# Re-staggered software pipeline of the attention phase: score and probability work split into per-group stages, attention outputs moved to other score banks, lags and semaphore counts rebased

A Trainium2 kernel in raw Bass, reviewed for correctness before it was run.

## The reference

~~~python
import numpy as np
import jax
import jax.numpy as jnp
def _softmax(x, axis=-1):
    return jax.nn.softmax(x, axis=axis)
def _gelu(x):
    return jax.nn.gelu(x, approximate=True)
def _silu(x):
    return jax.nn.silu(x)
def _sigmoid(x):
    return jax.nn.sigmoid(x)
def _layernorm(x, axis=-1, eps=1e-05):
    m = jnp.mean(x, axis=axis, keepdims=True)
    v = jnp.var(x, axis=axis, keepdims=True)
    return (x - m) / jnp.sqrt(v + eps)
def _scatter_add(tgt, idx, src, axis=0):
    return tgt.at[idx].add(src)
def _segment_sum(src, seg, n):
    return jax.ops.segment_sum(src, seg, n)
kernel_name = 'mk_xattn_ffn_d1_seqx_r4_2069c9'
def setup_inputs(seed: int=0):
    np.random.seed(seed)
    _w = jnp.asarray
    def _rec_inputs():
        import jax
        import jax.numpy as jnp
        _rk = jax.random.key(seed)
        x = 7.22e-05 + 1 * jax.random.normal(jax.random.fold_in(_rk, 1), (32, 128, 512), jnp.float32)
        _lenS = 128 - jax.random.randint(jax.random.fold_in(_rk, 7), (32,), 0, max(1, 128 // 4) + 1, jnp.int32)
        _lenS2 = 128 - jax.random.randint(jax.random.fold_in(_rk, 8), (32,), 0, max(1, 128 // 4) + 1, jnp.int32)
        _ctx_2048P = jax.random.normal(jax.random.fold_in(_rk, 11), (32, 16, 512), jnp.float32)
        _ctx_2048c = jax.random.dirichlet(jax.random.fold_in(_rk, 511), 0.3 * jnp.ones((16,), jnp.float32), (32, 128))
        _ctx_2048t = jnp.einsum('bsk,bkd->bsd', _ctx_2048c, _ctx_2048P)
        _ctx_2048t = _ctx_2048t * jax.lax.rsqrt(jnp.mean(jnp.square(_ctx_2048t)) + 1e-12) * 0.953939
        ctx_2048 = 4.13588e-05 + 0.999923 * (_ctx_2048t + 0.3 * jax.random.normal(jax.random.fold_in(_rk, 611), (32, 128, 512), jnp.float32))
        return (x, ctx_2048)
    x, ctx_2048 = _rec_inputs()
    def _L0_xattn_setup():
        import math
        import jax, jax.numpy as jnp
        import numpy as np
        HEADS = 16
        MASKED_BIAS = -10000.0
        def _mha(q, k, v):
            B, Sq, D = q.shape
            Sk = k.shape[-2]
            hd = D // HEADS
            qh = q.reshape(B, Sq, HEADS, hd).transpose(0, 2, 1, 3)
            kh = k.reshape(B, Sk, HEADS, hd).transpose(0, 2, 1, 3)
            vh = v.reshape(B, Sk, HEADS, hd).transpose(0, 2, 1, 3)
            scores = jnp.einsum('bhqd,bhkd->bhqk', qh, kh) / math.sqrt(hd)
            qi = jnp.arange(Sq)[:, None] + (Sk - Sq)
            ki = jnp.arange(Sk)[None, :]
            causal = ki <= qi
            scores = jnp.where(causal[None, None], scores, jnp.asarray(MASKED_BIAS, scores.dtype))
            attn = jax.nn.softmax(scores, axis=-1)
            out = jnp.einsum('bhqk,bhkd->bhqd', attn, vh)
            return out.transpose(0, 2, 1, 3).reshape(B, Sq, D)
        key = jax.random.key(seed)
        kq, kk, kv = jax.random.split(key, 3)
        B, S, D = (4, 256, 512)
        q = jax.random.normal(kq, (B, S, D), dtype=jnp.float32)
        k = jax.random.normal(kk, (B, S, D), dtype=jnp.float32)
        v = jax.random.normal(kv, (B, S, D), dtype=jnp.float32)
        return {'q': q, 'k': k, 'v': v}
    _L0_xattn_all = _L0_xattn_setup()
    _L0_xattn_in = {k: v for k, v in _L0_xattn_all.items() if k in ()}
    del _L0_xattn_all
    def _L0_ffn_setup():
        import jax, jax.numpy as jnp
        import numpy as np
        BLOCK = 32
        SCALE_EMAX = 127.0
        def _quantize_elem(x, ebits, mfrac, max_norm):
            ax = jnp.abs(x)
            priv = jnp.floor(jnp.log2(jnp.where(ax == 0, 1.0, ax)))
            min_exp = float(-2 ** (ebits - 1) + 2)
            priv = jnp.maximum(priv, min_exp)
            scale = jnp.exp2(priv - mfrac)
            q = jnp.round(x / scale) * scale
            return jnp.clip(q, -max_norm, max_norm)
        def _quantize_mx(x, ebits, mfrac, emax_elem, max_norm):
            shp = x.shape
            xb = x.reshape(shp[:-1] + (shp[-1] // BLOCK, BLOCK))
            amax = jnp.max(jnp.abs(xb), axis=-1, keepdims=True)
            sexp = jnp.floor(jnp.log2(jnp.where(amax == 0, 1.0, amax))) - emax_elem
            sexp = jnp.clip(sexp, -SCALE_EMAX, SCALE_EMAX)
            scale = jnp.exp2(sexp)
            q = _quantize_elem(xb / scale, ebits, mfrac, max_norm) * scale
            return q.reshape(shp)
        def _q_act(x):
            return _quantize_mx(x, 2, 3.0, 2.0, 7.5)
        def _q_w(w):
            return _quantize_mx(w, 2, 1.0, 2.0, 6.0)
        def _mx_linear(x, w):
            return jnp.einsum('bsh,oh->bso', _q_act(x), _q_w(w))
        key = jax.random.key(seed)
        k1, k2, k3, k4 = jax.random.split(key, 4)
        B, S, H, I = (1, 1024, 512, 2048)
        x = jax.random.normal(k1, (B, S, H), dtype=jnp.float32)
        w_gate = jax.random.normal(k2, (I, H), dtype=jnp.float32) * 0.02
        w_up = jax.random.normal(k3, (I, H), dtype=jnp.float32) * 0.02
        w_down = jax.random.normal(k4, (H, I), dtype=jnp.float32) * 0.02
        return {'x': x, 'w_gate': w_gate, 'w_up': w_up, 'w_down': w_down}
    _L0_ffn_all = _L0_ffn_setup()
    _L0_ffn_in = {k: v for k, v in _L0_ffn_all.items() if k in ('w_gate', 'w_up', 'w_down')}
    del _L0_ffn_all
    return {'x': x, 'ctx_2048': ctx_2048, 'L0_ffn_w_gate': _L0_ffn_in['w_gate'], 'L0_ffn_w_up': _L0_ffn_in['w_up'], 'L0_ffn_w_down': _L0_ffn_in['w_down']}
def reference(x, ctx_2048, L0_ffn_w_gate, L0_ffn_w_up, L0_ffn_w_down):
    import jax
    import jax.numpy as jnp
    def _L0_xattn_ref(q, k, v):
        import math
        import jax, jax.numpy as jnp
        import numpy as np
        HEADS = 16
        MASKED_BIAS = -10000.0
        def _mha(q, k, v):
            B, Sq, D = q.shape
            Sk = k.shape[-2]
            hd = D // HEADS
            qh = q.reshape(B, Sq, HEADS, hd).transpose(0, 2, 1, 3)
            kh = k.reshape(B, Sk, HEADS, hd).transpose(0, 2, 1, 3)
            vh = v.reshape(B, Sk, HEADS, hd).transpose(0, 2, 1, 3)
            scores = jnp.einsum('bhqd,bhkd->bhqk', qh, kh) / math.sqrt(hd)
            qi = jnp.arange(Sq)[:, None] + (Sk - Sq)
            ki = jnp.arange(Sk)[None, :]
            causal = ki <= qi
            scores = jnp.where(causal[None, None], scores, jnp.asarray(MASKED_BIAS, scores.dtype))
            attn = jax.nn.softmax(scores, axis=-1)
            out = jnp.einsum('bhqk,bhkd->bhqd', attn, vh)
            return out.transpose(0, 2, 1, 3).reshape(B, Sq, D)
        return _mha(q, k, v)
    def _L0_ffn_ref(x, w_gate, w_up, w_down):
        import jax, jax.numpy as jnp
        import numpy as np
        BLOCK = 32
        SCALE_EMAX = 127.0
        def _quantize_elem(x, ebits, mfrac, max_norm):
            ax = jnp.abs(x)
            priv = jnp.floor(jnp.log2(jnp.where(ax == 0, 1.0, ax)))
            min_exp = float(-2 ** (ebits - 1) + 2)
            priv = jnp.maximum(priv, min_exp)
            scale = jnp.exp2(priv - mfrac)
            q = jnp.round(x / scale) * scale
            return jnp.clip(q, -max_norm, max_norm)
        def _quantize_mx(x, ebits, mfrac, emax_elem, max_norm):
            shp = x.shape
            xb = x.reshape(shp[:-1] + (shp[-1] // BLOCK, BLOCK))
            amax = jnp.max(jnp.abs(xb), axis=-1, keepdims=True)
            sexp = jnp.floor(jnp.log2(jnp.where(amax == 0, 1.0, amax))) - emax_elem
            sexp = jnp.clip(sexp, -SCALE_EMAX, SCALE_EMAX)
            scale = jnp.exp2(sexp)
            q = _quantize_elem(xb / scale, ebits, mfrac, max_norm) * scale
            return q.reshape(shp)
        def _q_act(x):
            return _quantize_mx(x, 2, 3.0, 2.0, 7.5)
        def _q_w(w):
            return _quantize_mx(w, 2, 1.0, 2.0, 6.0)
        def _mx_linear(x, w):
            return jnp.einsum('bsh,oh->bso', _q_act(x), _q_w(w))
        gate = _mx_linear(x, w_gate)
        up = _mx_linear(x, w_up)
        inter = jax.nn.silu(gate) * up
        return _mx_linear(inter, w_down)
    x = x + _L0_xattn_ref(_layernorm(x, axis=-1), ctx_2048, ctx_2048)
    x = x + _L0_ffn_ref(_layernorm(x, axis=-1), L0_ffn_w_gate, L0_ffn_w_up, L0_ffn_w_down)
    return x
_drawn_inputs = setup_inputs
def setup_inputs(seed=0):
    import zlib
    import numpy as np
    out = dict(_drawn_inputs(seed))
    spreads = {}
    factors = {}
    for name, (base, spread) in spreads.items():
        noise = np.random.default_rng([zlib.crc32(name.encode()), seed]).standard_normal(out[name].shape)
        drawn = base * np.exp(spread * noise) if base else spread * noise
        out[name] = jnp.asarray(drawn.astype(out[name].dtype))
    for name, factor in factors.items():
        out[name] = (out[name] * factor).astype(out[name].dtype)
    return out
~~~

## The kernel before

This version passed the check below.

Parts that the change does not touch are left out, as marked.

~~~python
from contextlib import ExitStack
import numpy as np
import concourse.bass as bass
from concourse import mybir
F32 = mybir.dt.float32
BF16 = mybir.dt.bfloat16
F16 = mybir.dt.float16
FP8 = mybir.dt.float8e4
I32 = mybir.dt.int32
ALU = mybir.AluOpType
ACT = mybir.ActivationFunctionType
AX = mybir.AxisListType.X
P = 128
TILES = 32
D = 512
HEADS = 16
HD = D // HEADS
I = 2048
EPS = 1e-5
MASKED = -10000.0
BLOCK = 32
NB = D // BLOCK
NK = D // P
CH = I // D
HG = 4
GROUPS = HEADS // HG
HV = HD + 1
HA = 12
KINDS = 3
EXP_FIELD = 0x7F800000
INV_BITS = float(250 << 23)
ACT_MAX = 7.5 / 64
W_MAX = 6.0 / 64
W_MIN_POW = 1.0 / 64
W_MAGIC = 1.5 * 2 ** 22
def blocks_last(ap):
    return ap.rearrange("p (j b) -> p j b", b=NB)
def build(nc, x, ctx_in, w_gate, w_up, w_down, identity, out):
    x_rows = x.rearrange("b s d -> (b s) d")
    ctx_rows = ctx_in.rearrange("b s d -> (b s) d")
    out_rows = out.rearrange("b s d -> (b s) d")
    with ExitStack() as whole:
        def tensors(stack):
            def sb(name, shape, dt):
                return stack.enter_context(nc.sbuf_tensor(name, shape, dt))
            def ps(name, shape, dt):
                return stack.enter_context(nc.psum_tensor(name, shape, dt))
            def sem(name):
                return stack.enter_context(nc.semaphore(name))
# ... lines 50 to 62 left out
class Tile:
    def __init__(self, pair, parity):
        self.pair, self.parity = pair, parity
        self.n = pair * 2 + parity
    def back(self, lag):
        parity = (self.parity - lag) % 2
        return Tile(self.pair - (lag - self.parity + parity) // 2, parity)
def pipeline(eng, stages):
    last = max(lag for lag, _ in stages)
    peeled = last // 2 + 1
    def step(pair, parity, whole):
        for lag, stage in stages:
            tile = Tile(pair, parity).back(lag)
            if whole or 0 <= tile.n < TILES:
                stage(tile)
    for pair in range(peeled):
        step(pair, 0, False)
        step(pair, 1, False)
    with eng.Fori(peeled, TILES // 2) as pair:
        step(pair, 0, True)
        step(pair, 1, True)
    for t in range(TILES, TILES + last):
        step(t // 2, t % 2, False)
def wait(eng, sem, n):
    if isinstance(n, int) and n <= 0:
        return
    eng.wait_ge(sem, n)
def settled(eng, passed):
    eng.sem_inc(passed, 1)
def capped(n, top):
    return min(n, top) if isinstance(n, int) else n
def at_tile(buffer, tile):
    return buffer[:, tile.n, :]
def attention_phase(nc, tensors, x_rows, ctx_rows, w_gate, w_up, w_down, identity,
                    x1, hT, gateT, upT, downT, ident, identb, passed):
    with ExitStack() as stack:
        sb, ps, sem = tensors(stack)
        ctx = sb("ctx", [P, 2, D], F32)
        v1 = sb("v1", [P, 2, HEADS, HV], BF16)
        v23 = sb("v23", [P, 2, 2, D], BF16)
        vrest = sb("vrest", [P, D], F32)
# ... lines 104 to 126 left out
        hq = sb("hq", [P, 2, D], BF16)
        wraw = sb("wraw", [P, KINDS, D], F32)
        wamax = sb("wamax", [P, KINDS * NB], F32)
        wpow = sb("wpow", [P, KINDS * NB], I32)
        winv = sb("winv", [P, KINDS * NB], I32)
        wfac = sb("wfac", [P, KINDS * NB], BF16)
        wy = sb("wy", [P, KINDS, D], F32)
        wM = sb("wM", [P, KINDS, D], BF16)
        wq = sb("wq", [P, KINDS, D], BF16)
        s_ps = ps("s_ps", [P, HG, GROUPS, P], F32)
        turn = ps("turn", [P, 2, D], F32)
        turnh = ps("turnh", [P, 2 * D], BF16)[:, 0:D]
        turnw = ps("turnw", [P, 2 * D], BF16)[:, 0:D]
        banks = s_ps[:, :, :, :].rearrange("p r g k -> p r (g k)")
        o_a = banks[:, 0, 0:HA * HV].rearrange("p (h e) -> p h e", e=HV)
        o_b = banks[:, 1, 0:(HEADS - HA) * HV].rearrange("p (h e) -> p h e", e=HV)
        ident_in = sem("ident_in")
        identb_ready = sem("identb_ready")
        half_ready = sem("half_ready")
        x_in = [sem(f"x_in{u}") for u in range(2)]
        ctx_in = [sem(f"ctx_in{u}") for u in range(2)]
        w_in = sem("w_in")
        ln_steps = sem("ln_steps")
        rstd_steps = sem("rstd_steps")
        ones_ready = sem("ones_ready")
        v1_ready = sem("v1_ready")
        vrest_ready = sem("vrest_ready")
        v2_ready = sem("v2_ready")
        v3_ready = sem("v3_ready")
        turned = sem("turned")
        qk_copied = sem("qk_copied")
        p1_ready = sem("p1_ready")
# ... lines 159 to 172 left out
        th_free = sem("th_free")
        tw_ready = sem("tw_ready")
        tw_free = sem("tw_free")
        ws_steps = sem("ws_steps")
        wy_ready = sem("wy_ready")
        wM_steps = sem("wM_steps")
        wr_steps = sem("wr_steps")
        wq_steps = sem("wq_steps")
        X1 = 5
        X1_O_READ = 4
        def wait_after(eng, sem, tile, back, n):
            if not (isinstance(tile.n, int) and tile.n < back):
                eng.wait_ge(sem, (tile.n - back) * GROUPS + n)
        def turn_q(tile):
            return capped(tile.n * 2, TILES * 2) + after_probs(tile.n - 1)
        def after_probs(n):
            return 0 if isinstance(n, int) and n < 0 else n * GROUPS
        def turn_p(tile, g):
            return capped((tile.n + 2) * 2, TILES * 2) + tile.n * GROUPS + g
        block = stack.enter_context(nc.Block())
        @block.sync
        def _(sp):
            gate_v = w_gate.rearrange("(m b r j) d -> m r j b d", m=CH, b=NB, r=NK)
            up_v = w_up.rearrange("(m b r j) d -> m r j b d", m=CH, b=NB, r=NK)
            down_v = w_down.rearrange("(o p) (m d) -> o m p d", p=P, d=D)
            sp.dma_start(ident[:, :], identity).then_inc(ident_in, 16)
            def load_x(tile):
                wait(sp, ln_steps, (tile.n - 1) * 3)
                settled(sp, passed)
                sp.dma_start(x1[:, tile.n, :], x_rows[bass.ds(tile.n * P, P), :]
                             ).then_inc(x_in[tile.parity], 16)
            def load_ctx(tile):
                u = tile.parity
                wait(sp, qk_copied, (tile.n - 1) * 2)
                settled(sp, passed)
                wait(sp, vrest_ready, tile.n - 1)
                settled(sp, passed)
                sp.dma_start(ctx[:, u, :], ctx_rows[bass.ds(tile.n * P, P), :]
                             ).then_inc(ctx_in[u], 16)
            def load_weights(tile):
                if tile.parity:
                    return
                wait(sp, wM_steps, tile.pair * 2)
                settled(sp, passed)
                i = tile.pair
                if isinstance(i, int):
                    at = (slice(i // NK, i // NK + 1), slice(i % NK, i % NK + 1))
                else:
                    at = (bass.ds(i // NK, 1), bass.ds(i % NK, 1))
                for k, view in enumerate((gate_v, up_v)):
                    sp.dma_start(wraw[:, k, :],
                                 view[at].rearrange("m r j b d -> (m r j) b d")).then_inc(w_in, 16)
                sp.dma_start(wraw[:, 2, :], down_v[at].rearrange("o m p d -> (o m p) d")
                             ).then_inc(w_in, 16)
            pipeline(sp, [(0, load_x), (1, load_ctx), (0, load_weights)])
        @block.tensor
        def _(pe):
            pe.wait_ge(ident_in, 16)
            pe.wait_ge(identb_ready, 1)
            def turn_hidden(tile):
                pe.wait_ge(hq_steps, tile.n * 2 + 2)
                wait(pe, th_free, tile.n)
                for k in range(NK):
                    mm = nc.tensor.transpose(turnh[:, k * P:(k + 1) * P],
                                             hq[:, tile.parity, k * P:(k + 1) * P], identb[:, :])
                mm.then_inc(th_ready, 1)
            def turn_weights(tile):
                if tile.parity:
                    return
                pe.wait_ge(wq_steps, tile.pair * 2 + 2)
                for kind in range(KINDS):
                    wait(pe, tw_free, tile.pair * KINDS + kind)
                    for k in range(NK):
                        mm = nc.tensor.transpose(turnw[:, k * P:(k + 1) * P],
                                                 wq[:, kind, k * P:(k + 1) * P], identb[:, :])
                    mm.then_inc(tw_ready, 1)
            def turn_qk(tile):
                u = tile.parity
                pe.wait_ge(ln_steps, tile.n * 3 + 3)
                wait(pe, qk_copied, tile.n * 2 - 1)
                wait_after(pe, p2_ready, tile, 2, 3)
                for g in range(GROUPS):
                    mm = nc.tensor.transpose(turn[:, 0, g * P:(g + 1) * P],
                                             qn[:, g * P:(g + 1) * P], ident[:, :])
                mm.then_inc(turned, 1)
                pe.wait_ge(ctx_in[u], (tile.pair + 1) * 16)
                wait(pe, qk_copied, tile.n * 2)
                wait_after(pe, p2_ready, tile, 2, 4)
                for g in range(GROUPS):
                    mm = nc.tensor.transpose(turn[:, 1, g * P:(g + 1) * P],
                                             ctx[:, u, g * P:(g + 1) * P], ident[:, :])
                mm.then_inc(turned, 1)
            def score(tile):
                pe.wait_ge(qk_copied, (tile.n + 1) * 2)
                wait(pe, s_copied, tile.n * HG)
                if not (isinstance(tile.n, int) and tile.n < 2):
                    pe.wait_ge(x1_steps, (tile.n - 2) * X1 + X1_O_READ)
                for g in range(GROUPS):
                    for r in range(HG):
                        rows = slice(r * HD, (r + 1) * HD)
                        mm = nc.tensor.matmul(s_ps[:, r, g, :], qT[rows, g, :], kT[rows, g, :],
                                              start=True, stop=True)
                mm.then_inc(s_ready, 1)
            def turn_probs_and_weigh(tile):
                u = tile.parity
                def turn_group(g):
                    pe.wait_ge(probs_ready, tile.n * HG + g + 1)
                    if g < 2:
                        pe.wait_ge(qk_copied, capped((tile.n + 1) * 2 + g + 1, TILES * 2))
                    else:
                        pe.wait_ge(p2_ready, tile.n * GROUPS + g - 1)
                    for r in range(HG):
                        mm = nc.tensor.transpose(turn[:, g % 2, r * P:(r + 1) * P],
                                                 probs[:, u, g * HG + r, :], ident[:, :])
                    mm.then_inc(turned, 1)
                def weigh_group(g):
                    if g == 0:
                        pe.wait_ge(v3_ready, tile.n + 1)
                        pe.wait_ge(ones_ready, 1)
                        wait(pe, x1_steps, (tile.n - 1) * X1 + X1_O_READ)
                    bank = (g * HG) // HA
                    pe.wait_ge(s_copied, capped((tile.n + 1) * HG + bank + 1, TILES * HG))
                    pe.wait_ge(p2_ready, tile.n * GROUPS + g + 1)
                    for r in range(HG):
                        n, head = g * HG + r, r * HG + g
                        cols = slice(head * HD, (head + 1) * HD)
                        o = o_a[:, n, :] if n < HA else o_b[:, n - HA, :]
                        for part, p in enumerate((p1T, p2T)):
                            p = p[:, g % 2, r, :]
                            nc.tensor.matmul(o, p, v1[:, u, head, :], start=(part == 0), stop=False)
                            nc.tensor.matmul(o[:, 0:HD], p, v23[:, u, 0, cols],
                                             start=False, stop=False)
                            mm = nc.tensor.matmul(o[:, 0:HD], p, v23[:, u, 1, cols],
                                                  start=False, stop=(part == 1))
                    mm.then_inc(pv_done, 1)
                turn_group(0)
                for g in range(GROUPS):
                    if g + 1 < GROUPS:
                        turn_group(g + 1)
                    weigh_group(g)
            pipeline(pe, [(3, turn_probs_and_weigh), (1, turn_qk), (3, turn_weights),
                          (5, turn_hidden), (1, score)])
        @block.scalar
        def _(act):
            act.wait_ge(ident_in, 16)
            nc.scalar.activation(identb[:, :], ident[:, :], ACT.Copy).then_inc(identb_ready, 1)
            def copy_hidden(tile):
                act.wait_ge(th_ready, tile.n + 1)
                nc.scalar.activation(hT[:, tile.n, :], turnh, ACT.Copy).then_inc(th_free, 1)
            def copy_weights(tile):
                if tile.parity:
                    return
                i = tile.pair
                for kind in range(KINDS):
                    act.wait_ge(tw_ready, i * KINDS + kind + 1)
                    if kind < 2:
                        to = (gateT, upT)[kind][:, :, bass.ds(i * P, P)]
                    else:
                        to = downT[:, bass.ds(i % NK * NK, NK), bass.ds(i // NK * P, P)]
                    nc.scalar.activation(to, turnw.rearrange("p (k c) -> p k c", k=NK),
                                         ACT.Copy).then_inc(tw_free, 1)
            def copy_qk(tile):
                wait(act, s_ready, tile.n)
                act.wait_ge(turned, turn_q(tile) + 1)
                nc.scalar.activation(qT[:, :, :].rearrange("p g c -> p (g c)"), turn[:, 0, :],
                                     ACT.Copy).then_inc(qk_copied, 1)
                act.wait_ge(turned, turn_q(tile) + 2)
                nc.scalar.activation(kT[:, :, :].rearrange("p g c -> p (g c)"), turn[:, 1, :],
                                     ACT.Copy).then_inc(qk_copied, 1)
            def copy_scores(tile, g):
                if g == 0:
                    wait(act, pv_done, (tile.n - 1) * GROUPS)
                    act.wait_ge(s_ready, tile.n + 1)
                nc.scalar.activation(probs[:, tile.parity, g * HG:(g + 1) * HG, :],
                                     s_ps[:, g, :, :], ACT.Copy).then_inc(s_copied, 1)
            def first_part(tile, g):
                act.wait_ge(turned, turn_p(tile, g) + 1)
                wait(act, pv_done, tile.n * GROUPS + g - 1)
                nc.scalar.activation(p1T[:, g % 2, :, :].rearrange("p r c -> p (r c)"),
                                     turn[:, g % 2, :], ACT.Copy).then_inc(p1_ready, 1)
            def split_values(tile):
                u = tile.parity
                act.wait_ge(ctx_in[u], (tile.pair + 1) * 16)
                wait(act, pv_done, (tile.n - 1) * GROUPS)
                nc.scalar.activation(v1[:, u, :, 0:HD],
                                     ctx[:, u, :].rearrange("p (h e) -> p h e", e=HD), ACT.Copy
                                     ).then_inc(v1_ready, 1)
            def split_values_again(tile):
                act.wait_ge(vrest_ready, tile.n + 1)
                nc.scalar.activation(v23[:, tile.parity, 0, :], vrest[:, :], ACT.Copy
                                     ).then_inc(v2_ready, 1)
            def exponentials(tile):
                u = tile.parity
                for g in range(HG):
                    act.wait_ge(smax_ready, tile.n * HG + g + 1)
                    for n in range(g * HG, (g + 1) * HG):
                        s = probs[:, u, n, :]
                        last = nc.scalar.activation(s, s, ACT.Exp, bias=smax[:, u, n:n + 1])
                    last.then_inc(probs_ready, 1)
            def scores_group(g):
                return 2, lambda t: copy_scores(t, g)
            def probs_group(g):
                return 3, lambda t: first_part(t, g)
            pipeline(act, [scores_group(0), probs_group(0), scores_group(1), probs_group(1),
                           scores_group(2), scores_group(3), (2, split_values), probs_group(2),
                           probs_group(3), (1, copy_qk), (3, copy_weights), (5, copy_hidden),
                           (2, exponentials), (2, split_values_again)])
        @block.gpsimd
        def _(pool):
            nc.gpsimd.memset(minus_half[:, :], -0.5).then_inc(half_ready, 1)
            nc.gpsimd.memset(v1[:, :, :, HD:HV], 1.0).then_inc(ones_ready, 1)
            pool.wait_ge(half_ready, 1)
            def value_rest(tile):
                u = tile.parity
                pool.wait_ge(v1_ready, tile.n + 1)
                wait(pool, v3_ready, tile.n)
                nc.gpsimd.tensor_tensor(vrest[:, :].rearrange("p (h e) -> p h e", e=HD),
                                        ctx[:, u, :].rearrange("p (h e) -> p h e", e=HD),
                                        v1[:, u, :, 0:HD], ALU.subtract).then_inc(vrest_ready, 1)
            def third_part(tile):
                u = tile.parity
                pool.wait_ge(v2_ready, tile.n + 1)
                nc.gpsimd.tensor_tensor(v23[:, u, 1, :], vrest[:, :], v23[:, u, 0, :],
                                        ALU.subtract).then_inc(v3_ready, 1)
            def inverse_root(tile):
                u = tile.parity
                pool.wait_ge(ln_steps, tile.n * 3 + 2)
# ... lines 400 to 404 left out
                nc.gpsimd.tensor_tensor(rstd[:, u, 1:2], rstd[:, u, 0:1], minus_half[:, :],
                                        ALU.pow).then_inc(rstd_steps, 1)
            def inverse_root2(tile):
                u = tile.parity
                pool.wait_ge(ln2_steps, tile.n * 3 + 2)
# ... lines 410 to 414 left out
                nc.gpsimd.tensor_tensor(rstd2[:, u, 1:2], rstd2[:, u, 0:1], minus_half[:, :],
                                        ALU.pow).then_inc(rstd2_steps, 1)
            def mask(tile):
                for g in range(GROUPS):
                    pool.wait_ge(s_copied, tile.n * GROUPS + g + 1)
                    settled(pool, passed)
                    s = probs[:, tile.parity, g * HG:(g + 1) * HG, :]
                    nc.gpsimd.affine_select(out=s, in_=s, compare_op=ALU.is_ge, fill=MASKED, base=0,
                                            pattern=[[0, HG], [-1, P]],
                                            channel_multiplier=1).then_inc(s_masked, 1)
            def round_hidden(tile):
                pool.wait_ge(q_steps, tile.n * 4 + 4)
                wait(pool, hq_steps, tile.n * 2 - 1)
                settled(pool, passed)
                nc.gpsimd.tensor_tensor(blocks_last(z8[:, :]), blocks_last(h[:, :]),
                                        inv[:, :].bitcast(F32).unsqueeze(1).to_broadcast([P, BLOCK, NB]),
                                        ALU.mult, saturate=False).then_inc(z_ready, 1)
            def normalise_weights(tile):
                if tile.parity:
                    return
# ... lines 435 to 442 left out
                last.then_inc(wy_ready, 1)
            def round_weights(tile):
                if tile.parity:
                    return
                pool.wait_ge(wM_steps, tile.pair * 2 + 2)
                settled(pool, passed)
                nc.gpsimd.tensor_tensor(wy[:, :, :], wM[:, :, :], wy[:, :, :],
                                        ALU.subtract).then_inc(wr_steps, 1)
            def round_weights_back(tile):
                if tile.parity:
                    return
                pool.wait_ge(wr_steps, tile.pair * 2 + 1)
                wait(pool, tw_ready, tile.pair * KINDS)
                settled(pool, passed)
                nc.gpsimd.tensor_tensor(wq[:, :, :], wM[:, :, :], wy[:, :, :],
                                        ALU.subtract).then_inc(wr_steps, 1)
            pipeline(pool, [(2, mask), (4, round_hidden), (2, value_rest), (2, round_weights),
                            (2, round_weights_back), (1, normalise_weights),
                            (3, inverse_root2), (0, inverse_root),
                            (2, third_part)])
        @block.vector
        def _(dve):
            def statistics(tile):
                u = tile.parity
                dve.wait_ge(x_in[u], (tile.pair + 1) * 16)
                settled(dve, passed)
                nc.vector.bn_stats(stats[:, :], x1[:, tile.n, :]).then_inc(ln_steps, 1)
                dve.wait_ge(ln_steps, tile.n * 3 + 1)
                settled(dve, passed)
                nc.vector.bn_aggr(mv[:, u, :], stats[:, :]).then_inc(ln_steps, 1)
            def normalise(tile):
                u = tile.parity
                dve.wait_ge(rstd_steps, tile.n * 2 + 2)
                wait(dve, qk_copied, tile.n * 2 - 1)
                nc.vector.tensor_scalar(qn[:, :], x1[:, tile.n, :], mv[:, u, 0:1],
                                        rstd[:, u, 1:2], ALU.subtract, ALU.mult
                                        ).then_inc(ln_steps, 1)
            def second_part(tile, g):
                dve.wait_ge(p1_ready, tile.n * GROUPS + g + 1)
                nc.vector.tensor_tensor(p2T[:, g % 2, :, :].rearrange("p r c -> p (r c)"),
                                        turn[:, g % 2, :],
                                        p1T[:, g % 2, :, :].rearrange("p r c -> p (r c)"),
                                        ALU.subtract).then_inc(p2_ready, 1)
            def maxima(tile, g):
                u = tile.parity
                dve.wait_ge(s_masked, tile.n * HG + g + 1)
                nc.vector.tensor_reduce(smax[:, u, g * HG:(g + 1) * HG],
                                        probs[:, u, g * HG:(g + 1) * HG, :], AX, ALU.max,
                                        negate=True).then_inc(smax_ready, 1)
            def residual(tile):
                base = tile.n * X1
                full, rest = HA // GROUPS, HG - HA // GROUPS
                dve.wait_ge(pv_done, (tile.n + 1) * GROUPS)
                wait(dve, x1_steps, base)
                wait(dve, z_ready, tile.n)
                nc.vector.reciprocal(rsum[:, 0:HA], o_a[:, :, HD]).then_inc(x1_steps, 1)
                nc.vector.reciprocal(rsum[:, HA:], o_b[:, :, HD]).then_inc(x1_steps, 1)
                dve.wait_ge(x1_steps, base + 2)
                by_place = attn.rearrange("p (g r) e -> p r g e", r=HG)
                nc.vector.tensor_tensor(by_place[:, 0:full],
                                        o_a[:, :, 0:HD].rearrange("p (r g) e -> p r g e", g=GROUPS),
                                        rsum[:, 0:HA].rearrange("p (r g) -> p r g", g=GROUPS)
                                        .unsqueeze(3).to_broadcast([P, full, GROUPS, HD]),
                                        ALU.mult).then_inc(x1_steps, 1)
                nc.vector.tensor_tensor(by_place[:, full:],
                                        o_b[:, :, 0:HD].rearrange("p (r g) e -> p r g e", g=GROUPS),
                                        rsum[:, HA:].rearrange("p (r g) -> p r g", g=GROUPS)
                                        .unsqueeze(3).to_broadcast([P, rest, GROUPS, HD]),
                                        ALU.mult).then_inc(x1_steps, 1)
                dve.wait_ge(x1_steps, base + 4)
                nc.vector.tensor_tensor(x1[:, tile.n, :], x1[:, tile.n, :],
                                        h[:, :],
                                        ALU.add).then_inc(x1_steps, 1)
                dve.wait_ge(x1_steps, base + 5)
                settled(dve, passed)
                nc.vector.bn_stats(stats2[:, :], x1[:, tile.n, :]).then_inc(ln2_steps, 1)
# ... lines 519 to 521 left out
            def block_factors(values, a, pw, iv, f, sem, base):
# ... lines 523 to 529 left out
                nc.vector.tensor_scalar(f, pw.bitcast(F32), 16.0, None, ALU.mult).then_inc(sem, 1)
            def hidden(tile):
                u = tile.parity
                dve.wait_ge(rstd2_steps, tile.n * 2 + 2)
# ... lines 534 to 540 left out
                block_factors(h[:, :].rearrange("p (j b) -> p b j", b=NB), amax[:, :], powr[:, :],
                              inv[:, :], fac[:, :], q_steps, tile.n * 4)
            def finish_hidden(tile):
                u = tile.parity
                dve.wait_ge(z_ready, tile.n + 1)
# ... lines 546 to 550 left out
                nc.vector.tensor_tensor(blocks_last(hq[:, u, :]), blocks_last(zb[:, :]),
                                        fac[:, :].unsqueeze(1).to_broadcast([P, BLOCK, NB]),
                                        ALU.mult).then_inc(hq_steps, 1)
            def weight_factors(tile):
                if tile.parity:
                    return
                dve.wait_ge(w_in, (tile.pair + 1) * 16 * KINDS)
                wait(dve, wy_ready, tile.pair)
                wait(dve, wq_steps, tile.pair * 2)
                block_factors(wraw[:, :, :].rearrange("p k (b j) -> p (k b) j", j=BLOCK),
                              wamax[:, :], wpow[:, :], winv[:, :], wfac[:, :], ws_steps,
                              tile.pair * 4)
            def weight_steps(tile):
                if tile.parity:
                    return
# ... lines 566 to 570 left out
                nc.vector.tensor_scalar(wM[:, :, :], wraw[:, :, :], W_MIN_POW, W_MAGIC,
                                        ALU.max, ALU.mult).then_inc(wM_steps, 1)
            def finish_weights(tile):
                if tile.parity:
                    return
                dve.wait_ge(wr_steps, tile.pair * 2 + 2)
                nc.vector.tensor_scalar(wq[:, :, :], wq[:, :, :], W_MAX, -W_MAX,
                                        ALU.min, ALU.max).then_inc(wq_steps, 1)
                dve.wait_ge(wq_steps, tile.pair * 2 + 1)
                for k in range(KINDS):
                    w = wq[:, k, :].rearrange("p (j b) -> p j b", b=NB)
                    f = wfac[:, k * NB:(k + 1) * NB]
                    last = nc.vector.tensor_tensor(
                        w, w, f.unsqueeze(1).to_broadcast([P, BLOCK, NB]), ALU.mult)
                last.then_inc(wq_steps, 1)
            def probs_group(g):
                return 3, lambda t: second_part(t, g)
            def maxima_group(g):
                return 2, lambda t: maxima(t, g)
            pipeline(dve, [probs_group(0), probs_group(1), (4, hidden), maxima_group(0),
                           probs_group(2), maxima_group(1), probs_group(3), maxima_group(2),
                           maxima_group(3), (1, normalise), (3, residual), (0, statistics),
                           (4, finish_hidden), (1, weight_steps), (2, finish_weights),
                           (0, weight_factors)])
def ffn_phase(nc, tensors, out_rows, x1, hT, gateT, upT, downT, identb, passed):
    with ExitStack() as stack:
        sb, ps, sem = tensors(stack)
        hTs = sb("hTs", [P, 2, NK, P], BF16)
        sg = sb("sg", [P, 2, D], F32)
        inter = sb("inter", [P, 2, D], F32)
        amax = sb("famax", [P, 2, NB], F32)
        powr = sb("fpowr", [P, 2, NB], I32)
        inv = sb("finv", [P, 2, NB], I32)
        fac = sb("ffac", [P, 2, NB], BF16)
        z8 = sb("fz8", [P, 2, D], FP8)
        zb = sb("fzb", [P, 2, D], BF16)
# ... lines 607 to 630 left out
        def _(pe):
            def products(tile, m):
# ... lines 633 to 637 left out
                for w, to in ((gateT, g_ps), (upT, u_ps)):
                    for k in range(NK):
                        mm = nc.tensor.matmul(to[:, s, :], hTs[:, tile.parity, k, :],
                                              w[:, k, cols], start=(k == 0), stop=(k == NK - 1))
                    mm.then_inc(gu_ready, 1)
            def turn_chunk(tile, m):
                c, s = chunk(tile, m), m % 2
                pe.wait_ge(iq_steps, c * 2 + 2)
                wait(pe, iT_ready, c - 1)
                for k in range(NK):
                    mm = nc.tensor.transpose(t_ps[:, s, k * P:(k + 1) * P],
                                             iq[:, s, k * P:(k + 1) * P], identb[:, :])
                mm.then_inc(t_ready, 1)
            def down(tile, m):
                if m == 0:
# ... lines 653 to 659 left out
                if m == CH - 1:
                    mm.then_inc(y_ready, 1)
            pipeline(pe, [(0, lambda t: products(t, 0)), (1, lambda t: turn_chunk(t, 2)),
                          (1, lambda t: down(t, 0)),
# ... lines 664 to 669 left out
        @block.scalar
        def _(act):
            def place_hidden(tile):
                wait(act, gu_ready, chunk(tile, 0) * 2 - CH * 2)
                nc.scalar.activation(hTs[:, tile.parity, :, :].rearrange("p k c -> p (k c)"),
                                     hT[:, tile.n, :], ACT.Copy).then_inc(h_ready, 1)
            def silu(tile, m):
                c, s = chunk(tile, m), m % 2
                act.wait_ge(gu_ready, c * 2 + 1)
                wait(act, inter_ready, c - 1)
                nc.scalar.activation(sg[:, s, :], g_ps[:, s, :], ACT.Silu).then_inc(silu_ready, 1)
            def factor(tile, m):
                c, s = chunk(tile, m), m % 2
                act.wait_ge(f_steps, c * 3 + 2)
                wait(act, iq_steps, c * 2 - 2)
                nc.scalar.activation(fac[:, s, :], powr[:, s, :].bitcast(F32), ACT.Copy,
                                     scale=16.0).then_inc(fac_ready, 1)
            def copy_chunk(tile, m):
                c, s = chunk(tile, m), m % 2
                act.wait_ge(t_ready, c + 1)
                if m == 0:
                    wait(act, y_ready, tile.n - 1)
                nc.scalar.activation(iT[:, tile.parity, m, :], t_ps[:, s, 0:D], ACT.Copy
                                     ).then_inc(iT_ready, 1)
# ... lines 694 to 703 left out
        def _(pool):
            def round_chunk(tile, m):
# ... lines 706 to 709 left out
                nc.gpsimd.tensor_tensor(blocks_last(z8[:, s, :]), blocks_last(inter[:, s, :]),
                                        inv[:, s, :].bitcast(F32).unsqueeze(1).to_broadcast(
                                            [P, BLOCK, NB]), ALU.mult, saturate=False).then_inc(z_ready, 1)
            pipeline(pool, [(0, lambda t, m=m: round_chunk(t, m)) for m in range(CH)])
        @block.vector
        def _(dve):
            def multiply(tile, m):
# ... lines 717 to 726 left out
                nc.vector.tensor_reduce(a, inter[:, s, :].rearrange("p (j b) -> p b j", b=NB), AX,
                                        ALU.max, apply_absolute_value=True).then_inc(f_steps, 1)
                dve.wait_ge(f_steps, base + 1)
                nc.vector.tensor_scalar(pw, a.bitcast(I32), EXP_FIELD, None, ALU.bitwise_and
# ... lines 731 to 757 left out
        @block.sync
        def _(sp):
            def store(tile):
                u = tile.parity
                sp.wait_ge(out_ready, tile.n + 1)
                settled(sp, passed)
                sp.dma_start(out_rows[bass.ds(tile.n * P, P), :], y[:, u, :]
                             ).then_inc(out_done[u], 16)
            pipeline(sp, [(0, store)])
            for u in range(2):
                sp.wait_ge(out_done[u], 16 * TILES // 2)
def kernel(x, ctx_2048, L0_ffn_w_gate, L0_ffn_w_up, L0_ffn_w_down):
    import concourse.bacc as bacc
# ... lines 771 to 773 left out
    for name, a in (("x", x), ("ctx", ctx_2048), ("w_gate", L0_ffn_w_gate), ("w_up", L0_ffn_w_up),
# ... lines 775 to 777 left out
        args.append(nc.dram_tensor(f"{name}_dram", a.shape, mybir.dt.from_np(a.dtype),
                                   kind="ExternalInput").ap())
    args.append(nc.dram_tensor("out_dram", (TILES, P, D), F32, kind="ExternalOutput").ap())
# ... lines 781 to 784 left out
~~~

## The change

The attention phase is rescheduled so that PE can alternate score banks, probability transposes, value products and weight transposes instead of running each as one long block. The Q/K copies move one step later, and everything downstream of the scores moves with them. The value accumulators go to score banks 2 and 3, so that banks 0 and 1 can take the next tile's scores while the previous tile's outputs are still live. The wait values on `turned`, `qk_copied`, `p2_ready` and `s_copied` are recomputed for the new order.

~~~diff
--- before.py
+++ after.py
@@ -25,8 +25,9 @@
 HG = 4
 GROUPS = HEADS // HG
 HV = HD + 1
 HA = 12
+O_BANK = 2
 KINDS = 3
 EXP_FIELD = 0x7F800000
 INV_BITS = float(250 << 23)
 ACT_MAX = 7.5 / 64
@@ -82,8 +83,10 @@
         step(pair, 0, True)
         step(pair, 1, True)
     for t in range(TILES, TILES + last):
         step(t // 2, t % 2, False)
+def at(lag, stage, *which):
+    return lag, lambda tile: stage(tile, *which)
 def wait(eng, sem, n):
     if isinstance(n, int) and n <= 0:
         return
     eng.wait_ge(sem, n)
@@ -137,10 +140,10 @@
         turn = ps("turn", [P, 2, D], F32)
         turnh = ps("turnh", [P, 2 * D], BF16)[:, 0:D]
         turnw = ps("turnw", [P, 2 * D], BF16)[:, 0:D]
         banks = s_ps[:, :, :, :].rearrange("p r g k -> p r (g k)")
-        o_a = banks[:, 0, 0:HA * HV].rearrange("p (h e) -> p h e", e=HV)
-        o_b = banks[:, 1, 0:(HEADS - HA) * HV].rearrange("p (h e) -> p h e", e=HV)
+        o_a = banks[:, O_BANK, 0:HA * HV].rearrange("p (h e) -> p h e", e=HV)
+        o_b = banks[:, O_BANK + 1, 0:(HEADS - HA) * HV].rearrange("p (h e) -> p h e", e=HV)
         ident_in = sem("ident_in")
         identb_ready = sem("identb_ready")
         half_ready = sem("half_ready")
         x_in = [sem(f"x_in{u}") for u in range(2)]
@@ -183,13 +186,13 @@
         def wait_after(eng, sem, tile, back, n):
             if not (isinstance(tile.n, int) and tile.n < back):
                 eng.wait_ge(sem, (tile.n - back) * GROUPS + n)
         def turn_q(tile):
-            return capped(tile.n * 2, TILES * 2) + after_probs(tile.n - 1)
+            return tile.n * 2 + after_probs(tile.n - 2)
         def after_probs(n):
             return 0 if isinstance(n, int) and n < 0 else n * GROUPS
         def turn_p(tile, g):
-            return capped((tile.n + 2) * 2, TILES * 2) + tile.n * GROUPS + g
+            return capped((tile.n + 3) * 2, TILES * 2) + tile.n * GROUPS + g
         block = stack.enter_context(nc.Block())
         @block.sync
         def _(sp):
             gate_v = w_gate.rearrange("(m b r j) d -> m r j b d", m=CH, b=NB, r=NK)
@@ -223,9 +226,9 @@
                     sp.dma_start(wraw[:, k, :],
                                  view[at].rearrange("m r j b d -> (m r j) b d")).then_inc(w_in, 16)
                 sp.dma_start(wraw[:, 2, :], down_v[at].rearrange("o m p d -> (o m p) d")
                              ).then_inc(w_in, 16)
-            pipeline(sp, [(0, load_x), (1, load_ctx), (0, load_weights)])
+            pipeline(sp, [(0, load_x), (0, load_weights), (1, load_ctx)])
         @block.tensor
         def _(pe):
             pe.wait_ge(ident_in, 16)
             pe.wait_ge(identb_ready, 1)
@@ -235,103 +238,100 @@
                 for k in range(NK):
                     mm = nc.tensor.transpose(turnh[:, k * P:(k + 1) * P],
                                              hq[:, tile.parity, k * P:(k + 1) * P], identb[:, :])
                 mm.then_inc(th_ready, 1)
-            def turn_weights(tile):
+            def turn_weights(tile, kind):
                 if tile.parity:
                     return
                 pe.wait_ge(wq_steps, tile.pair * 2 + 2)
-                for kind in range(KINDS):
-                    wait(pe, tw_free, tile.pair * KINDS + kind)
-                    for k in range(NK):
-                        mm = nc.tensor.transpose(turnw[:, k * P:(k + 1) * P],
-                                                 wq[:, kind, k * P:(k + 1) * P], identb[:, :])
-                    mm.then_inc(tw_ready, 1)
+                wait(pe, tw_free, tile.pair * KINDS + kind)
+                for k in range(NK):
+                    mm = nc.tensor.transpose(turnw[:, k * P:(k + 1) * P],
+                                             wq[:, kind, k * P:(k + 1) * P], identb[:, :])
+                mm.then_inc(tw_ready, 1)
             def turn_qk(tile):
                 u = tile.parity
                 pe.wait_ge(ln_steps, tile.n * 3 + 3)
                 wait(pe, qk_copied, tile.n * 2 - 1)
-                wait_after(pe, p2_ready, tile, 2, 3)
+                wait_after(pe, p2_ready, tile, 3, 3)
                 for g in range(GROUPS):
                     mm = nc.tensor.transpose(turn[:, 0, g * P:(g + 1) * P],
                                              qn[:, g * P:(g + 1) * P], ident[:, :])
                 mm.then_inc(turned, 1)
                 pe.wait_ge(ctx_in[u], (tile.pair + 1) * 16)
                 wait(pe, qk_copied, tile.n * 2)
-                wait_after(pe, p2_ready, tile, 2, 4)
+                wait_after(pe, p2_ready, tile, 3, 4)
                 for g in range(GROUPS):
                     mm = nc.tensor.transpose(turn[:, 1, g * P:(g + 1) * P],
                                              ctx[:, u, g * P:(g + 1) * P], ident[:, :])
                 mm.then_inc(turned, 1)
-            def score(tile):
-                pe.wait_ge(qk_copied, (tile.n + 1) * 2)
-                wait(pe, s_copied, tile.n * HG)
-                if not (isinstance(tile.n, int) and tile.n < 2):
+            def score(tile, r):
+                if r == 0:
+                    pe.wait_ge(qk_copied, (tile.n + 1) * 2)
+                wait_after(pe, s_copied, tile, 1, r + 1)
+                if r == O_BANK and not (isinstance(tile.n, int) and tile.n < 2):
                     pe.wait_ge(x1_steps, (tile.n - 2) * X1 + X1_O_READ)
+                rows = slice(r * HD, (r + 1) * HD)
                 for g in range(GROUPS):
-                    for r in range(HG):
-                        rows = slice(r * HD, (r + 1) * HD)
-                        mm = nc.tensor.matmul(s_ps[:, r, g, :], qT[rows, g, :], kT[rows, g, :],
-                                              start=True, stop=True)
-                mm.then_inc(s_ready, 1)
-            def turn_probs_and_weigh(tile):
-                u = tile.parity
-                def turn_group(g):
-                    pe.wait_ge(probs_ready, tile.n * HG + g + 1)
-                    if g < 2:
-                        pe.wait_ge(qk_copied, capped((tile.n + 1) * 2 + g + 1, TILES * 2))
-                    else:
-                        pe.wait_ge(p2_ready, tile.n * GROUPS + g - 1)
-                    for r in range(HG):
-                        mm = nc.tensor.transpose(turn[:, g % 2, r * P:(r + 1) * P],
-                                                 probs[:, u, g * HG + r, :], ident[:, :])
-                    mm.then_inc(turned, 1)
-                def weigh_group(g):
-                    if g == 0:
-                        pe.wait_ge(v3_ready, tile.n + 1)
-                        pe.wait_ge(ones_ready, 1)
-                        wait(pe, x1_steps, (tile.n - 1) * X1 + X1_O_READ)
-                    bank = (g * HG) // HA
-                    pe.wait_ge(s_copied, capped((tile.n + 1) * HG + bank + 1, TILES * HG))
-                    pe.wait_ge(p2_ready, tile.n * GROUPS + g + 1)
-                    for r in range(HG):
-                        n, head = g * HG + r, r * HG + g
-                        cols = slice(head * HD, (head + 1) * HD)
-                        o = o_a[:, n, :] if n < HA else o_b[:, n - HA, :]
-                        for part, p in enumerate((p1T, p2T)):
-                            p = p[:, g % 2, r, :]
-                            nc.tensor.matmul(o, p, v1[:, u, head, :], start=(part == 0), stop=False)
-                            nc.tensor.matmul(o[:, 0:HD], p, v23[:, u, 0, cols],
-                                             start=False, stop=False)
-                            mm = nc.tensor.matmul(o[:, 0:HD], p, v23[:, u, 1, cols],
-                                                  start=False, stop=(part == 1))
-                    mm.then_inc(pv_done, 1)
-                turn_group(0)
-                for g in range(GROUPS):
-                    if g + 1 < GROUPS:
-                        turn_group(g + 1)
-                    weigh_group(g)
-            pipeline(pe, [(3, turn_probs_and_weigh), (1, turn_qk), (3, turn_weights),
-                          (5, turn_hidden), (1, score)])
+                    mm = nc.tensor.matmul(s_ps[:, r, g, :], qT[rows, g, :], kT[rows, g, :],
+                                          start=True, stop=True)
+                if r == HG - 1:
+                    mm.then_inc(s_ready, 1)
+            def turn_probs(tile, g):
+                pe.wait_ge(probs_ready, tile.n * HG + g + 1)
+                if g < 2:
+                    pe.wait_ge(qk_copied, capped((tile.n + 2) * 2 + g + 1, TILES * 2))
+                else:
+                    pe.wait_ge(p2_ready, tile.n * GROUPS + g - 1)
+                for r in range(HG):
+                    mm = nc.tensor.transpose(turn[:, g % 2, r * P:(r + 1) * P],
+                                             probs[:, tile.parity, g * HG + r, :], ident[:, :])
+                mm.then_inc(turned, 1)
+            def weigh(tile, g):
+                u = tile.parity
+                if g == 0:
+                    pe.wait_ge(v3_ready, tile.n + 1)
+                    pe.wait_ge(ones_ready, 1)
+                    wait(pe, x1_steps, (tile.n - 1) * X1 + X1_O_READ)
+                bank = O_BANK + (g * HG) // HA
+                pe.wait_ge(s_copied, capped((tile.n + 1) * HG + bank + 1, TILES * HG))
+                pe.wait_ge(p2_ready, tile.n * GROUPS + g + 1)
+                for r in range(HG):
+                    n, head = g * HG + r, r * HG + g
+                    cols = slice(head * HD, (head + 1) * HD)
+                    o = o_a[:, n, :] if n < HA else o_b[:, n - HA, :]
+                    for part, p in enumerate((p1T, p2T)):
+                        p = p[:, g % 2, r, :]
+                        nc.tensor.matmul(o, p, v1[:, u, head, :], start=(part == 0), stop=False)
+                        nc.tensor.matmul(o[:, 0:HD], p, v23[:, u, 0, cols],
+                                         start=False, stop=False)
+                        mm = nc.tensor.matmul(o[:, 0:HD], p, v23[:, u, 1, cols],
+                                              start=False, stop=(part == 1))
+                mm.then_inc(pv_done, 1)
+            pipeline(pe, [(6, turn_hidden), at(3, turn_weights, 0), at(4, turn_probs, 0),
+                          at(4, turn_probs, 1), at(2, score, 0), at(4, weigh, 0),
+                          at(4, turn_probs, 2), at(3, turn_weights, 1), at(4, weigh, 1),
+                          at(4, turn_probs, 3), at(2, score, 1), at(4, weigh, 2),
+                          at(3, turn_weights, 2), at(4, weigh, 3), (1, turn_qk),
+                          at(2, score, 2), at(2, score, 3)])
         @block.scalar
         def _(act):
             act.wait_ge(ident_in, 16)
             nc.scalar.activation(identb[:, :], ident[:, :], ACT.Copy).then_inc(identb_ready, 1)
             def copy_hidden(tile):
                 act.wait_ge(th_ready, tile.n + 1)
                 nc.scalar.activation(hT[:, tile.n, :], turnh, ACT.Copy).then_inc(th_free, 1)
-            def copy_weights(tile):
+            def copy_weights(tile, kind):
                 if tile.parity:
                     return
                 i = tile.pair
-                for kind in range(KINDS):
-                    act.wait_ge(tw_ready, i * KINDS + kind + 1)
-                    if kind < 2:
-                        to = (gateT, upT)[kind][:, :, bass.ds(i * P, P)]
-                    else:
-                        to = downT[:, bass.ds(i % NK * NK, NK), bass.ds(i // NK * P, P)]
-                    nc.scalar.activation(to, turnw.rearrange("p (k c) -> p k c", k=NK),
-                                         ACT.Copy).then_inc(tw_free, 1)
+                act.wait_ge(tw_ready, i * KINDS + kind + 1)
+                if kind < 2:
+                    to = (gateT, upT)[kind][:, :, bass.ds(i * P, P)]
+                else:
+                    to = downT[:, bass.ds(i % NK * NK, NK), bass.ds(i // NK * P, P)]
+                nc.scalar.activation(to, turnw.rearrange("p (k c) -> p k c", k=NK),
+                                     ACT.Copy).then_inc(tw_free, 1)
             def copy_qk(tile):
                 wait(act, s_ready, tile.n)
                 act.wait_ge(turned, turn_q(tile) + 1)
                 nc.scalar.activation(qT[:, :, :].rearrange("p g c -> p (g c)"), turn[:, 0, :],
@@ -368,16 +368,14 @@
                     for n in range(g * HG, (g + 1) * HG):
                         s = probs[:, u, n, :]
                         last = nc.scalar.activation(s, s, ACT.Exp, bias=smax[:, u, n:n + 1])
                     last.then_inc(probs_ready, 1)
-            def scores_group(g):
-                return 2, lambda t: copy_scores(t, g)
-            def probs_group(g):
-                return 3, lambda t: first_part(t, g)
-            pipeline(act, [scores_group(0), probs_group(0), scores_group(1), probs_group(1),
-                           scores_group(2), scores_group(3), (2, split_values), probs_group(2),
-                           probs_group(3), (1, copy_qk), (3, copy_weights), (5, copy_hidden),
-                           (2, exponentials), (2, split_values_again)])
+            pipeline(act, [(2, copy_qk), at(3, copy_scores, 0), at(3, copy_scores, 1),
+                           at(4, first_part, 0), at(3, copy_scores, 2), at(4, first_part, 1),
+                           at(3, copy_scores, 3), (3, split_values), at(3, copy_weights, 0),
+                           (6, copy_hidden), at(4, first_part, 2), at(3, copy_weights, 1),
+                           at(4, first_part, 3), (3, split_values_again), (3, exponentials),
+                           at(3, copy_weights, 2)])
         @block.gpsimd
         def _(pool):
             nc.gpsimd.memset(minus_half[:, :], -0.5).then_inc(half_ready, 1)
             nc.gpsimd.memset(v1[:, :, :, HD:HV], 1.0).then_inc(ones_ready, 1)
@@ -455,12 +453,11 @@
                 wait(pool, tw_ready, tile.pair * KINDS)
                 settled(pool, passed)
                 nc.gpsimd.tensor_tensor(wq[:, :, :], wM[:, :, :], wy[:, :, :],
                                         ALU.subtract).then_inc(wr_steps, 1)
-            pipeline(pool, [(2, mask), (4, round_hidden), (2, value_rest), (2, round_weights),
-                            (2, round_weights_back), (1, normalise_weights),
-                            (3, inverse_root2), (0, inverse_root),
-                            (2, third_part)])
+            pipeline(pool, [(3, mask), (3, value_rest), (5, round_hidden), (2, round_weights),
+                            (3, third_part), (2, round_weights_back), (1, normalise_weights),
+                            (4, inverse_root2), (0, inverse_root)])
         @block.vector
         def _(dve):
             def statistics(tile):
                 u = tile.parity
@@ -582,17 +579,13 @@
                     f = wfac[:, k * NB:(k + 1) * NB]
                     last = nc.vector.tensor_tensor(
                         w, w, f.unsqueeze(1).to_broadcast([P, BLOCK, NB]), ALU.mult)
                 last.then_inc(wq_steps, 1)
-            def probs_group(g):
-                return 3, lambda t: second_part(t, g)
-            def maxima_group(g):
-                return 2, lambda t: maxima(t, g)
-            pipeline(dve, [probs_group(0), probs_group(1), (4, hidden), maxima_group(0),
-                           probs_group(2), maxima_group(1), probs_group(3), maxima_group(2),
-                           maxima_group(3), (1, normalise), (3, residual), (0, statistics),
-                           (4, finish_hidden), (1, weight_steps), (2, finish_weights),
-                           (0, weight_factors)])
+            pipeline(dve, [at(4, second_part, 0), at(4, second_part, 1), (5, hidden),
+                           at(3, maxima, 0), at(4, second_part, 2), at(3, maxima, 1),
+                           at(4, second_part, 3), at(3, maxima, 2), at(3, maxima, 3),
+                           (1, normalise), (4, residual), (0, statistics), (5, finish_hidden),
+                           (1, weight_steps), (2, finish_weights), (0, weight_factors)])
 def ffn_phase(nc, tensors, out_rows, x1, hT, gateT, upT, downT, identb, passed):
     with ExitStack() as stack:
         sb, ps, sem = tensors(stack)
         hTs = sb("hTs", [P, 2, NK, P], BF16)
~~~

## The check

The check is the build for the chip, then a run in the instruction-level simulator with its race detector on. The run must end, and the outputs must be finite and agree with the reference within bounds. The ways it can end:

A. it passes
B. a data race: two accesses to the same memory (SBUF, PSUM or DRAM) that nothing orders, a PSUM bank conflict among them
C. a semaphore race: a wait that different increments can meet, or an increment or clear that is not ordered with a wait and can change what the wait sees
D. deadlock or hang: instructions wait on each other for ever, whether the build finds the cycle, the simulator stops, or the run times out
E. NaN or inf turns up in an output or on the way
F. wrong values: finite, but they differ from the reference by more than the check allows
G. a read of memory that was never written or still holds another tile's data, or an access out of bounds
H. the build refuses the kernel: no space, an operand or instruction that the hardware rules do not allow, or a check of the builder such as low-precision accumulation
I. the chip stops the program with an error

## The review, before the run

Step t runs `turn_qk(t-1)`, `score(t-2)`, `copy_scores(t-3)`, and `turn_probs`/`weigh`/`residual(t-4)`. It also runs `hidden(t-5)` and `turn_hidden(t-6)`.

**`turned` counts.**
- PE issues four `turn_probs(t-4)` increments, then two from `turn_qk(t-1)`.
- Before `turn_qk(n)` the count is 2n + 4·max(0, n-2), which is `tile.n * 2 + after_probs(tile.n - 2)`. For n=3 that is 6+4.
- Before `turn_probs(n, g)`, tiles 0..n+2 have turned Q/K, giving min(2(n+3), 64) + 4n + g, which is `turn_p`. For n=28 that is 62, and for n=29 it is 64.
- Inside the Fori n is at most 27, so an uncapped symbolic value is exact.

**`turn` banks.**
- `turn_probs(n, 0/1)` follows `turn_qk(n+2)` and waits `(tile.n + 2) * 2 + g + 1`: correct.
- For n=30 and 31 the cap makes that wait empty. The previous tile's `weigh(2)` and `weigh(3)` already waited for `p2_ready`, and PE runs in order, so the readers are done.
- `turn_qk(n)` follows `turn_probs(n-3, 2/3)`, so back=3 with counts 3 and 4 is right.

**`s_ps` banks 2 and 3, shared with `o_a` and `o_b`.** The sequence has three links:
- `copy_scores(t-3, 2)` precedes `weigh(t-4, 0)` through `s_copied >= (t-3)*4+3`. Bank 3 uses +4 at g=3, where 12//12=1.
- `residual(t-4)` waits for `pv_done`, and its fourth step precedes `score(t-2, 2)` through `(tile.n - 2) * X1 + X1_O_READ`. Bank 3 follows in PE order.
- `weigh(n, 0)` also waits for `residual(n-1)`.

Banks 0 and 1 need only `wait_after(pe, s_copied, tile, 1, r + 1)`. No two engines meet in one bank. Each score group keeps one row tile per bank, and no accumulation group stays open across an interleaved stage.

**qT/kT/qn.** `s_ready` fires on the last r=3 matmul and PE completes in order, so `copy_qk(n)` waiting `s_ready >= n` protects the operands. `normalise` waits for the preceding Q copy.

**ctx.** `load_ctx(n)` waits for `qk_copied >= 2(n-1)` and `vrest_ready >= n-1`. `value_rest` itself waits for `v1_ready`, so all three readers of tile n-2 are covered, although values are now read at lag 3.

**probs, v1, v23, p1T, p2T.** These are held by `pv_done` at (n-1)·4 and 4n+g-1. `vrest` is held by `v3_ready`.

**Deadlock, with all engines at step t.**
- `load_ctx(t-1)` needs `value_rest(t-3)`, which needs `split_values(t-3)`. ACT reaches that after `first_part(t-4, 1)`. PE has issued the transposes for it well before `turn_qk(t-1)`.
- `first_part(2)` needs `weigh(0)`, which needs `copy_scores(t-3, 2)`, earlier on ACT.
- `turn_weights(1)` and `turn_weights(2)` need `copy_weights(0)` and `copy_weights(1)`, both earlier on ACT.
- `third_part(t-3)` needs `split_values_again`, which needs `first_part(3)`, `turn_probs(3)` and `weigh(1)`. None of these waits for later Pool work of this step.
- `residual(t-4)` needs `round_hidden(t-5)`, third on Pool, and `weigh(3)`. `score(2)` comes after it.
- `load_weights` now precedes `load_ctx`, but waits only for DVE's step t-1.

No cycle appears. In startup, `turn_qk(2)` needs `value_rest(0)`, which ACT's step 3 feeds. In the tail, `turn_hidden(31)` lands at step 37, inside the range.

**Lags.** `residual`, `inverse_root2`, `hidden`, `round_hidden`, `finish_hidden` and `turn_hidden` all move by one, so the relative order for `h`, `mv2`, `rstd2` and `hq` is kept. Weight lags are unchanged. With peeling of 4 on PE and ACT and 3 on Pool and DVE, no visible symbolic wait goes negative.

**Build.** There are no new tensors or semaphores. The local `at` in `load_weights` shadows the helper only in that function. The arithmetic is unchanged.

The place deserving least trust is the sharing of banks 2 and 3 between `score`, `weigh` and `residual`. After it come the omitted waits in `finish_hidden` and `hidden`, whose first symbolic tile is now 1.

Chances: A 86%, B 5%, C 2%, D 4%, E 0.5%, F 1%, G 0.5%, H 1%, I 0%.
Forecast: A.

## The result

The version passed the check.

## Which parts matter

Each of these was run through the same check:

- the change without its part at lines 253 to 260 (from `wait_after(pe, p2_ready, tile, 2, 3)`) of the kernel before: deadlocked ("DeadlockException: Deadlock detected! / simulate(): machine quiescent with 21 timeline(s) still parked — deadlock: /   core 0 I-122: parked on SemWait { wait: SyncWait { sync_type: semaphore, id: 113, ant_name: Some("vrest_ready"), wait_mode: sem_ge_reg, wait_value: None, wait_reg: Some("SP_tmp_115") }, receive_overhead_ns: 0 }")

## Why

The version passed. One part was also run without its change, and that run settles that part. The other slips named below are traced from the printed code and marked as not run.

**The `p2_ready` wait before the Q/K transposes.** `turn` holds Q and K in its two banks, then probability groups 0 and 1, then groups 2 and 3. Before overwriting it, `turn_qk(n)` must wait for the last probability tile that PE has already turned.
- Call step t the pass in which a stage of lag L handles tile t-L. `turn_probs` has lag 4 and `turn_qk` lag 1. So `turn_qk(n)` runs in step n+1, after the groups of tile n-3.
- `wait_after(pe, p2_ready, tile, 3, 3)` and its partner with count 4 name exactly that tile.
- Before the change `turn_probs` had lag 3, so the distance was 2.

With distance 2 left in place, the run ended in "Deadlock detected!". In code order the waiter is `turn_qk(2)` in PE step 3, the first tile that `wait_after` with 2 does not skip. It asks for `p2_ready >= 3`. The holder is `turn_probs(0, 2)` in PE step 4, later in the same instruction stream. PE waits for work it has not yet issued.

The printed park on `vrest_ready` is a consequence:
- ACT stops in step 4 at `copy_qk(2)`, before `copy_scores(1, ·)` and `split_values(1)`.
- `value_rest(1)` therefore never runs and `vrest_ready` stays at 1.
- SP reaches `load_ctx(3)`, which needs 2. That is step 4, the first half of the trip with pair 2; SP's loop starts at pair 1, which fits the register-held wait value.

**The rebased `turned` counts.** Before `turn_qk(n)`, PE has done 2n Q/K increments and four for each of max(0, n-2) tiles. This is `tile.n * 2 + after_probs(tile.n - 2)`. With `tile.n - 1` kept, `copy_qk(2)` would ask for 9 while `turned` stands at 6. The next increment, `turn_probs(0, 0)`, itself waits for `qk_copied >= 5`, so this would hang (not run).

**`turn` on the way to the probabilities.** `turn_probs(n, 0)` overwrites the Q of tile n+2, and `capped((tile.n + 2) * 2 + g + 1, TILES * 2)` waits for ACT's copy of it. With `n + 1`, the wait would be met by the previous tile's copy and PE could write under ACT's read (not run).

**Score banks 2 and 3.** They pass through three uses:
- `score(n+1, 2)` in step n+3 is read by `copy_scores(n+1, 2)`. Then `weigh(n, 0)` writes, held by `bank = O_BANK + (g * HG) // HA`. Without `O_BANK` the count would name bank 0's copy, and PE could overwrite unread scores in bank 2 (not run).
- `residual(n)` reads the sums after `pv_done` reaches 4(n+1).
- `score(n+2, 2)` waits for `(tile.n - 2) * X1 + X1_O_READ`, which is 5n+4, past both products of `residual(n)`. It must stand after `weigh(n, 3)` in the list, because `residual(n)` needs that group. Placed earlier, PE would wait for itself (not run).

**Per-bank score release.** `wait_after(pe, s_copied, tile, 1, r + 1)` asks for the copy of bank r of the previous tile. ACT makes these copies in order, so the count identifies the bank.

**What is not settled.** Only one part was removed, so no run shows that the other rebased counts are necessary. The rest of the 21 parked timelines are not printed. The lines left out above are known only through the pass. No timing was shown, so whether the schedule is faster is open.

## On a chip

No chip run is shown. The Trainium skill's "PSUM — Partial Sum Buffer" page says that the hardware does not arbitrate when two engines touch one bank and quadrant at the same time, so the bank 2 and 3 hand-over rests on the semaphores and the PE order traced in the code. Speed on a chip is also open.

## The review in hindsight

The forecast was right. The step that decided it was stating each stage's lag first and then deriving every rebased count from it. "`turn_qk(n)` follows `turn_probs(n-3, 2/3)`, so back=3 with counts 3 and 4 is right" names the very part whose removal deadlocked. The startup remark, "`turn_qk(2)` needs `value_rest(0)`, which ACT's step 3 feeds", also counts out correctly.

The review treated that wait only as protection of the `turn` banks. The run shows that it also decides whether the kernel can move: a distance of 2 names a tile that PE turns one step later. The deadlock list goes through several cross-engine waits of step t but does not include this `p2_ready` wait. It did not block, since its increments come from `second_part(t-4, 2/3)` on DVE, fed by `turn_probs(t-4, 2/3)`, which are earlier on PE. Writing that line down would have shown how tight it is.

The least-trusted place, the sharing of banks 2 and 3, held in the passing run. No run with that part altered is shown.

## What to carry to other kernels

When the lags of a software pipeline change, recompute every wait that names a tile by distance from the lags of the waiting and the producing stage and from their order within the step. A distance left one too small can ask an engine for work that it issues later itself, and the kernel then hangs, as the run without the new distance did. The engine named in a deadlock message may only be downstream: follow the semaphore back to the first wait that nothing already issued can meet.
